# A change to a kernel

A Trainium2 kernel in raw Bass. Each change is traced through the code before it is run; then its result is given, and at the end why.

## The inputs

From the reference program:

~~~python
kernel_name = 'mk_cond_seq_d4_seqx_r8_7ae296'
~~~

The reference program's inputs, by name, type and shape:

~~~text
x: float32 [32, 128, 144]
cond_1152: float32 [32, 144]
L0_cond_g1: float32 [1]
L0_cond_g2: float32 [1]
L0_cond_qkv_w: float32 [432, 144]
L0_cond_qkv_b: float32 [432]
L0_cond_qg: float32 [1]
L0_cond_kg: float32 [1]
L0_cond_proj_w: float32 [144, 144]
L0_cond_proj_b: float32 [144]
L0_cond_fc1_w: float32 [576, 144]
L0_cond_fc1_b: float32 [576]
L0_cond_fc2_w: float32 [144, 576]
L0_cond_fc2_b: float32 [144]
L0_cond_ada_w: float32 [864, 144]
L0_cond_ada_b: float32 [864]
L1_cond_w_qkv: float32 [144, 432]
L1_cond_b_qkv: float32 [432]
L1_cond_w_proj: float32 [144, 144]
L1_cond_b_proj: float32 [144]
L1_cond_w_fc1: float32 [144, 576]
L1_cond_b_fc1: float32 [576]
L1_cond_w_fc2: float32 [576, 144]
L1_cond_b_fc2: float32 [144]
L1_cond_w_ada: float32 [144, 864]
L1_cond_b_ada: float32 [864]
L2_cond_qkv_w: float32 [144, 432]
L2_cond_qkv_b: float32 [432]
L2_cond_out_w: float32 [144, 144]
L2_cond_out_b: float32 [144]
L2_cond_w1: float32 [144, 576]
L2_cond_b1: float32 [576]
L2_cond_w2: float32 [576, 144]
L2_cond_b2: float32 [144]
L2_cond_ada_w: float32 [144, 864]
L2_cond_ada_b: float32 [864]
L3_cond_qkv_w: float32 [144, 432]
L3_cond_qkv_b: float32 [432]
L3_cond_proj_w: float32 [144, 144]
L3_cond_proj_b: float32 [144]
L3_cond_fc1_w: float32 [144, 576]
L3_cond_fc1_b: float32 [576]
L3_cond_fc2_w: float32 [576, 144]
L3_cond_fc2_b: float32 [144]
L3_cond_ada_w: float32 [144, 864]
L3_cond_ada_b: float32 [864]
~~~

## The kernel

This version passes the check below. Parts that the changes do not touch are left out, as marked.

~~~python
from contextlib import ExitStack
import concourse.bass as bass
from concourse import mybir
F32 = mybir.dt.float32
BF16 = mybir.dt.bfloat16
ALU = mybir.AluOpType
ACT = mybir.ActivationFunctionType
AX_X = mybir.AxisListType.X
LAYERS = 4
FLOW = "aaat"
KINDS = "a" * LAYERS
SEQS, TOK, DIM = 32, 128, 144
HEADS = 16
HD = DIM // HEADS
HIDDEN = 4 * DIM
REM = DIM - 128
COPIES = 7
REM_ROWS = COPIES * REM
MID_ROW, LOW_ROW, BIAS_ROW = 64, 96, 48
GB = 4
GT = GB * TOK
H1_BUFS = 3
GROUPS = SEQS // GB
NG = LAYERS * GROUPS
QKM = 96
QKT = 2 * DIM // QKM
FCT = 5
# ... lines 28 to 31 left out
HALF = 64
# ... lines 33 to 38 left out
O_ROW = 96
CH = 4
# ... lines 41 to 77 left out
BANK = {name: use[:2] for name, use in USES.items()}
def uses_of(g):
    J, L, M, P, Q = g + 1, g + 2, g + 3, g - 1, g - 2
# ... lines 81 to 88 left out
    order += [("M0", Q)] + scores[1] + [("OD0", g), ("T1_0", M)]
    order += [("T1_1", M)] + scores[2] + ([] if t else [("V0", J)]) + ([("X0", L), ("X1", L)] if late else [])
# ... lines 91 to 97 stand in the diff
    USE_BEFORE[_use] = _last.get(BANK[_use[0]])
    _last[BANK[_use[0]]] = _use
W_QK, W_V, W_F1 = 0, 2 * DIM, 3 * DIM
# ... lines 101 to 106 stand in the diff
    "n1_stats": GB, "n1_aggr": GB, "n1_var": 3, "n1_rstd": 1, "n1_ready": GB + 1,
    "n2_stats": GB, "n2_aggr": GB, "n2_var": 3, "n2_rstd": 1, "n2_ready": GB + 1,
# ... lines 109 to 130 left out
def blocks_kernel(nc, t, out):
    ctx = ExitStack()
    with ctx:
# ... lines 134 to 138 left out
        w_h = [sb(f"w_h{l}", [128, W_COLS]) for l in range(LAYERS)]
        w_h_rem = [sb(f"w_h_rem{l}", [128, W_COLS], BF16) for l in range(LAYERS)]
        w_o = [sb(f"w_o{l}", [128, DIM]) for l in range(LAYERS)]
        w_o_rem = [sb(f"w_o_rem{l}", [128, DIM]) for l in range(LAYERS)]
        w_f2 = [sb(f"w_f2{l}", [128, FCT, DIM]) for l in range(LAYERS)]
        mod_main = sb("mod_main", [128, LAYERS, 4, SEQS])
        mod_rem = sb("mod_rem", [REM_ROWS, LAYERS, 4, SEQS])
        ident = sb("ident", [128, 128])
# ... lines 147 to 158 left out
        h1T_rem = [sb(f"h1T_rem{i}", [128, GT], BF16) for i in range(H1_BUFS)]
        h2T = sb("h2T", [128, GT])
        h2T_rem = sb("h2T_rem", [128, GT], BF16)
# ... lines 162 to 168 left out
        HALF_STACK = HEADS * GT // 2 // 2
# ... lines 170 to 173 left out
        v_aug = v_room[:, :].rearrange("p (b h r) -> p b h r", b=GB, h=HEADS)
# ... lines 175 to 185 left out
        oT_rem = sb("oT_rem", [128, GT])
        gates = sb("gates", [128, 2, GB, DIM])
        gated = [sb(f"gated{i}", [128, 2, 2 * DIM]) for i in range(2)]
        gelu = sb("gelu", [128, FCT, GT])
        pick = sb("pick", [QKM, QKT, 2 * HEADS])
        spread = sb("spread", [2 * HEADS, 2 * DIM])
        head_gain = sb("head_gain", [2 * HEADS, 1])
        norm_room = sb("norm_room", [128, 2 * HALF_STACK])
        n0 = QKT * GT
# ... lines 195 to 200 left out
        v_mix = sb("v_mix", [128, GB, DIM])
        pad_rows = HALF - MASK_ROW
        pads = h_rest[0:pad_rows, :].bitcast(BF16)
        pad_q, pad_k = pads[:, 0:GT], pads[:, GT:2 * GT]
        mask_q = sb("mask_q", [SAME, GT], BF16)
        table_use = sb("table_use", [1, 3])
        cT = sb("cT", [128, SEQS])
        cT_rem = sb("cT_rem", [REM + 1, SEQS])
        c_exp = sb("c_exp", [128, 2, SEQS])
        c_exp_rem = sb("c_exp_rem", [REM, 2, SEQS])
        silu = sb("silu", [128, SEQS])
        silu_rem = sb("silu_rem", [REM + 1, SEQS])
        w_ada = [stack_room[:, l * 6 * DIM:(l + 1) * 6 * DIM] for l in range(LAYERS)]
        flat = gelu[:, :, :].rearrange("p t n -> p (t n)")
# ... lines 215 to 222 stand in the diff
        w_parts = p_room[:, W_COLS:2 * W_COLS].bitcast(BF16).rearrange("p (i n) -> p i n", i=2)
        copier = sb("copier", [REM + 1, REM_ROWS])
        part_of = sb("part_of", [128, 3])
        gain = sb("gain", [128, 2])
        score_bank = [ps(f"score_bank{i}") for i in range(2)]
        st_bank = [ps(f"st_bank{i}") for i in range(2)]
# ... lines 229 to 235 stand in the diff
        v_dram = nc.dram_tensor("v_dram", [2, GT // 2, DIM], F32, kind="Internal").ap()
# ... lines 237 to 243 stand in the diff
            if name in TOKEN_ONLY:
                g = g - FIRST_TOKEN_GROUP
            value = unit * (n * g + k + 1)
            if value > 0 and g < NG:
                eng.wait_ge(S[name], value)
        def bank_of(use):
            at, i = BANK[use]
            return banks[at][i]
# ... lines 252 to 256 left out
        def pair_of(g, h):
            at = first_seq(g) + 2 * h
# ... lines 259 to 265 left out
        def score_columns(s, g, c, b, j, rows):
            at = c // 2 * HALF
# ... lines 268 to 276 left out
        @block.sync
# ... lines 278 to 303 stand in the diff
                eng.dma_start(gates[:, w, :, :].rearrange("p b n -> p (b n)"), src.partition_broadcast(128))\
                   .then_inc(S[f"gates{w}_loaded"], 16)
            def store_parts(L):
                if not ok(L):
                    return
                for i, (part, ready) in enumerate(((part_high, "qk_high"), (part_mid, "qk_mid"),
# ... lines 310 to 314 left out
                    for s, T, p0, p1 in ((0, 0, 0, QKM), (0, 1, 0, DIM - QKM), (1, 1, DIM - QKM, QKM), (1, 2, 0, QKM)):
                        copies = (Q_PARTS, K_PARTS)[s]
                        at = [c for c in range(len(copies)) if copies[c] == i]
                        step = (at[1] - at[0] if len(at) > 1 else 1) * DIM
                        r = at[0] * DIM + T * QKM + p0 - s * DIM
                        rows = stack_dram[L % 2][s].rearrange("r h n -> (r h) n")
                        if len(at) == 1:
                            eng.dma_start(rows[r:r + p1 - p0, :], part[p0:p1, T, :]).then_inc(S["parts_stored"], 16)
                        else:
                            dst = bass.AP(rows.tensor, rows.offset + r * GT,
                                          [[GT, p1 - p0], [step * GT, len(at)], [1, GT]])
                            src = part[p0:p1, T, :].rearrange("p (o n) -> p o n", o=1)\
                                .broadcast_to([p1 - p0, len(at), GT])
                            eng.dma_start(dst, src).then_inc(S["parts_stored"], 16)
            def load_stack(L):
                if not ok(L):
# ... lines 331 to 338 stand in the diff
                        for s in range(2):
                            for f in range(2):
                                at = f * HEADS // 2 + k * n
                                eng.dma_start(stack[L % 2][s][f * HALF:(f + 1) * HALF, k * n * GT:(k + 1) * n * GT],
                                              stack_dram[L % 2][s, :, at:at + n, :].rearrange("r h n -> r (h n)"))\
# ... lines 344 to 348 left out
                for k, loaded in enumerate(("stack_loaded", "stack_rest_loaded")):
                    for s in range(2):
                        for f in range(2):
                            rows = stage[s][f * HALF:(f + 1) * HALF, :].rearrange("r (h n) -> r h n", h=HEADS)
# ... lines 353 to 355 left out
            def mask_on(L):
                need(eng, "stack_loaded", L - 2, STACK_LOADS - 1)
                need(eng, "stack_rest_loaded", L - 2, STACK_LOADS - 1)
                eng.dma_start(stack_dram[L % 2][0, MASK_ROW:MASK_ROW + SAME], mask_q[:, :]
                              .rearrange("p (o n) -> p o n", o=1).broadcast_to([SAME, HEADS, GT]))\
                   .then_inc(setup["mask_on"], 16)
                eng.wait_ge(setup["mask_on"], 16 * (L - FIRST_TOKEN_GROUP + 1))
# ... lines 363 to 380 left out
            def load_max(g, b):
# ... lines 382 to 387 left out
                for f in range(2):
                    at = f * HALF
                    row = f * HALF + MAX_ROW
                    eng.dma_start(stack[g % 2][0][row:row + 2, :].rearrange("r (h n) -> r h n", n=GT)
                                  [:, :, b * TOK:(b + 1) * TOK], max_T[at:at + HEADS, b, :]).then_inc(S[f"m_loaded{b}"], 16)
            def store_out(g):
                if not ok(g) or layer_of(g) < LAYERS - 1:
                    return
                need(eng, "x_mlp", g, 1)
# ... lines 397 to 406 stand in the diff
                store_values(J)
# ... lines 408 to 426 left out
            eng.wait_ge(setup["out"], 16 * GROUPS)
        @block.gpsimd
        def _(eng):
            eng.memset(ident[:, :], 0.0).then_inc(setup["const"], 1)
            eng.memset(pick[:, :, :], 0.0).then_inc(setup["const"], 1)
            eng.memset(spread[:, :], 0.0).then_inc(setup["const"], 1)
            eng.memset(neg_half[:, :], -0.5).then_inc(setup["const"], 1)
            eng.wait_ge(setup["const"], 4)
            eng.affine_select(out=ident[:, :], in_=ident[:, :], compare_op=ALU.not_equal, fill=1.0,
                              base=0, pattern=[[-1, 128]], channel_multiplier=1).then_inc(setup["const"], 1)
            heads = pick[:, :, :].rearrange("p t (s h) -> p t s h", s=2)
            for a in range(QKM // HEADS):
                eng.affine_select(out=heads, in_=heads, compare_op=ALU.not_equal, fill=1.0, base=-a * HEADS,
                                  pattern=[[0, QKT], [0, 2], [-1, HEADS]], channel_multiplier=1)\
                   .then_inc(setup["const"], 1)
                eng.wait_ge(setup["const"], 6 + a)
            eng.affine_select(out=heads[:, :, 0, :], in_=heads[:, :, 0, :], compare_op=ALU.is_ge, fill=0.0,
                              base=DIM - 1, pattern=[[-QKM, QKT], [0, HEADS]], channel_multiplier=-1)\
               .then_inc(setup["const"], 1)
# ... lines 446 to 452 left out
            eng.tensor_copy(ident_b[:, :], ident[:, :]).then_inc(setup["const"], 1)
            for tile, value in ((max_T[:], 0.0), (max_parts[:], 0.0), (minus_row[:, :], 0.0), (pad_q, 0.0), (mask_q[:, :], 0.0),
                                (pad_k, MASKED)):
                eng.memset(tile, value).then_inc(setup["masks"], 1)
            eng.wait_ge(setup["masks"], 6)
            minus = minus_row[:, :].rearrange("p (f h) -> p f h", f=2)
            for i, first in enumerate((0, HEADS // 2)):
                eng.affine_select(out=minus, in_=minus, compare_op=ALU.not_equal, fill=-1.0, base=-first,
                                  pattern=[[-HALF, 2], [-1, HEADS // 2]], channel_multiplier=1)\
                   .then_inc(setup["masks"], 1)
                eng.wait_ge(setup["masks"], 7 + i)
            for tile, same in ((mask_q[:, :], 1.0), (pad_k, 0.0)):
                cols = tile.rearrange("p (n t) -> p n t", t=SAME)
                eng.affine_select(out=cols, in_=cols, compare_op=ALU.not_equal, fill=same, base=0,
                                  pattern=[[0, GT // SAME], [-1, SAME]], channel_multiplier=1)\
                   .then_inc(setup["masks"], 1)
            eng.wait_ge(setup["masks"], 10)
            eng.affine_select(out=pad_k, in_=pad_k, compare_op=ALU.is_ge, fill=-1.0, base=SAME - 1,
                              pattern=[[0, GT]], channel_multiplier=-1).then_inc(setup["masks"], 1)
            def mods_of(g, i):
# ... lines 473 to 475 left out
                at = first_seq(g)
# ... lines 477 to 481 left out
            def rstd_of(g, i):
                if not ok(g):
                    return
                need(eng, ("n1_var", "n2_var")[i], g, 2)
                need(eng, ("n1_ready", "n2_ready")[i], g - 1, GB - 1)
                eng.tensor_tensor(rstd[i][:, :], var[i][:, :], neg_half[:, :], ALU.pow)\
                   .then_inc(S[("n1_rstd", "n2_rstd")[i]], 1)
# ... lines 489 to 493 left out
            def low(L, T):
# ... lines 495 to 497 left out
                if T == 0:
# ... lines 499 to 507 stand in the diff
                mods_of(P, 1)
                mods_of(M, 0)
                rstd_of(M, 0)
                add_mlp(Q, 0)
                rstd_of(P, 1)
                add_mlp(Q, 1)
                if normed_heads(L):
                    for T in range(QKT):
                        low(L, T)
                if not normed_heads(M):
                    low(M, 0)
            for g in BODIES:
                body(g)
        @block.scalar
        def _(eng):
            eng.wait_ge(setup["c"], 32)
# ... lines 524 to 552 stand in the diff
                eng.activation(table_use[:, 1 + k:2 + k], table_use[:, 0:1], func).then_inc(S[name], 1)
            def modulated(g, i, h):
# ... lines 555 to 558 left out
                if h == 0 and i == 0:
                    need(eng, "v_done", g - H1_BUFS, 1)
# ... lines 561 to 564 left out
                bank = bank_of(("T1_", "T2_")[i] + str(h))
# ... lines 566 to 645 left out
            def copy_o(g, b):
# ... lines 647 to 653 left out
                eng.activation(o_feat[:, b % 2, :], o_bank[b % 2][:, 0:2 * TOK], ACT.Copy).then_inc(S["o_copied"], 1)
            def copy_oT(g, b):
# ... lines 656 to 659 left out
                bank = bank_of(f"OD{b}")
                eng.activation(oT_rem[O_ROW:O_ROW + REM, b * TOK:(b + 1) * TOK],
                               bank[O_ROW:O_ROW + REM, TOK:2 * TOK], ACT.Copy)
                eng.activation(oT[:, b * TOK:(b + 1) * TOK], bank[:, 0:TOK], ACT.Copy).then_inc(S["oT_ready"], 1)
            def gelus(g, tiles):
# ... lines 665 to 667 left out
                for T in tiles:
                    need(eng, "fc1_done", g, T)
# ... lines 670 to 682 stand in the diff
                mixed_values(g, 0)
# ... lines 684 to 735 left out
                if not normed_heads(M):
                    high(M, 0)
                copy_max(J, 1)
            for g in BODIES:
# ... lines 740 to 758 stand in the diff
            eng.memset(silu_rem[:, :], 1.0).then_inc(setup["silu"], 1)
            eng.wait_ge(setup["silu"], 3)
            eng.reciprocal(c_exp[:, 0, :], c_exp[:, 1, :]).then_inc(setup["silu"], 1)
            eng.reciprocal(c_exp_rem[:, 0, :], c_exp_rem[:, 1, :]).then_inc(setup["silu"], 1)
            eng.wait_ge(setup["silu"], 5)
# ... lines 764 to 789 stand in the diff
                for b in range(GB):
# ... lines 791 to 807 left out
            def normalise(g, i):
# ... lines 809 to 813 left out
                for b in range(GB):
                    if layer_of(g) == 0:
                        ins = eng.tensor_scalar(normed[i][:, b, :], rows_of(g, b), rstd[i][:, b:b + 1], None, ALU.mult)
# ... lines 817 to 819 left out
                    ins.then_inc(S[pre + "_ready"], 1)
                need(eng, pre + "_ready", g, GB - 1)
                eng.tensor_copy(normed_last[i][:, :, :].rearrange("p b (o n) -> p b o n", n=REM),
                                normed[i][:, :, 128:DIM].rearrange("p b (o n) -> p b o n", o=1)
                                .broadcast_to([128, GB, COPIES, REM])).then_inc(S[pre + "_ready"], 1)
# ... lines 825 to 920 left out
            def divide(g, b):
# ... lines 922 to 931 left out
                eng.tensor_tensor(o_tok[:, b % 2, :].rearrange("p (i n d) -> p i n d", i=2, d=HD), o[:, :, :, 0:HD],
                                  o_recip[:, b % 2, :].rearrange("p (i n r) -> p i n r", i=2, r=1)
                                  .broadcast_to([128, 2, HEADS // 2, HD]), ALU.mult).then_inc(S["o_normed"], 1)
# ... lines 935 to 942 left out
            def residual(g, h, which):
                if not ok(g):
                    return
                done, gated_name, x_name, use = (
# ... lines 947 to 956 left out
                eng.tensor_tensor(gated[which][:, h, :], bank_of(f"{use}{h}")[:, 0:2 * DIM],
                                  gates[:, which, 2 * h:2 * h + 2, :].rearrange("p b n -> p (b n)"), ALU.mult)\
                   .then_inc(S[gated_name], 1)
            def add_attention(g, h):
                if not ok(g):
# ... lines 962 to 992 stand in the diff
                    if l:
                        ins = eng.tensor_scalar(d[:, :, 1, :], v[:, :, 1, :], 1.0, None, ALU.add)
                    else:
# ... lines 996 to 1011 stand in the diff
                divide(P, 3)
# ... lines 1013 to 1017 left out
                maxima_of(g, 6)
# ... lines 1019 to 1033 stand in the diff
                if late:
                    newton(L)
# ... lines 1036 to 1061 left out
                if ok(M) and not (late and normed_heads(M)):
                    mid_or_raw(M, 0)
                order(J, 3)
                residual(g, 0, 0)
                divide(g, 2)
                add_attention(g, 0)
# ... lines 1068 to 1073 stand in the diff
        def _(eng):
            turn = iter([use for g in BODIES for use in uses_of(g)])
            def take(use, g):
                assert next(turn) == (use, g), (use, g)
                before = USE_BEFORE[use, g]
                if before is not None:
# ... lines 1080 to 1104 stand in the diff
                need(eng, ("n1_ready", "n2_ready")[i], g, GB)
                bank = take(("T1_", "T2_")[i] + str(h), g)
                for b in (0, 1):
                    src = normed[i][:, 2 * h + b, :]
                    eng.transpose(bank[:, b * 256:b * 256 + TOK], src[:, 0:128], ident[:, :])
                    ins = eng.transpose(bank[0:REM_ROWS, b * 256 + TOK:(b + 1) * 256],
                                        normed_last[i][:, 2 * h + b, :], ident[:, :])
                ins.then_inc(S[("t1_done", "t2_done")[i]], 1)
            def queries_keys(L, T):
# ... lines 1114 to 1118 left out
                bank = take(f"Q{T}", L)[0:QKM, :]
# ... lines 1120 to 1123 left out
            def head_norms(L):
                bank = take("N", L)
                for T in range(QKT):
                    need(eng, "qk_sq", L, T)
                    ins = eng.matmul(bank[0:2 * HEADS, :], pick[:, T, :], qk_sq[:, T, :], start=T == 0, stop=T == QKT - 1)
                ins.then_inc(S["norm_done"], 1)
# ... lines 1130 to 1235 left out
            def project(g, h):
# ... lines 1237 to 1241 left out
                for b in range(2):
# ... lines 1243 to 1245 left out
                    ins = eng.matmul(o, oT_rem[:, tok], w_o_rem[l][:, :], start=False, stop=True)
                ins.then_inc(S["proj_done"], 1)
            def up(g, tiles):
# ... lines 1249 to 1259 left out
                for o, cols in parts:
                    eng.matmul(o, w_h_rem[l][:, cols], h2T_rem[:, :], start=False, stop=True).then_inc(S["fc1_done"], 1)
            def down(g, h):
                if not ok(g):
                    return
                bank = take(f"M{h}", g)
                l = layer_of(g)
                for b in (2 * h, 2 * h + 1):
                    o = bank[:, (b % 2) * DIM:(b % 2 + 1) * DIM]
                    for T in range(FCT):
                        need(eng, "gelu_ready", g, T)
                        k = 128 if T < FCT - 1 else FCM[T] + 1
# ... lines 1272 to 1285 stand in the diff
                shifted_scores(g, 0)
                weighted_values(P, 7)
# ... lines 1288 to 1293 stand in the diff
                scores(g, 5)
                o_to_tokens(P, 3)
                if flow_is(g, "a"):
                    values(g, 1)
# ... lines 1298 to 1303 stand in the diff
                weighted_values(g, 1)
# ... lines 1305 to 1325 left out
                flip_rows(M, 0, 0)
# ... lines 1327 to 1332 stand in the diff
                    values(J, 0)
# ... lines 1334 to 1345 left out
                shifted_scores(g, 7)
# ... lines 1347 to 1361 stand in the diff
    import concourse.bacc as bacc
# ... lines 1363 to 1371 left out
    part_of = np.zeros((128, 3), np.float32)
    for part, rows in enumerate(((0, MID_ROW, LOW_ROW), (REM, MID_ROW + REM), (2 * REM,))):
# ... lines 1374 to 1400 left out
~~~

## The check

Each version is built for the chip and then run in the instruction-level simulator with its race detector on. The run must end, and the outputs must be finite and agree with the reference within bounds. A version can fail by a data race, a semaphore race, a deadlock, NaN or inf, wrong values, a read of memory that it has not written, or a refusal by the build. The simulator fills memory that was never written with NaN and refuses most reads of bytes that still belong to an earlier tile.

## Change 1, to the kernel above

~~~diff
--- before.py
+++ after.py
@@ -91,7 +91,8 @@
     order += ([] if late else scores[3]) + [("mT0", J), ("OD1", g)] + (scores[3] if late else [])
     order += [("M1", Q)] + ([("X2", L)] if late else []) + [("Q0", M), ("PJ0", g)] + scores[4] + [("mT1", J)]
     return [(name, of) for name, of in order if ok(of)]
-BODIES = range(-3, NG + 3)
+FIRST = -3
+BODIES = range(FIRST, NG + 3)
 USE_BEFORE = {}
 _last = {}
 for _use in [use for g in BODIES for use in uses_of(g)]:
@@ -101,6 +102,9 @@
 W_COLS = 3 * DIM + HIDDEN
 ONES = 10
 CONSTS = 4 + 1 + QKM // HEADS + 2 + 1 + 1
+X_LOADS = (GB, GB, 2 * GB, SEQS - 4 * GB)
+SPLITS = 7
+MODS = 2
 MASKS = 6 + 2 + 3
 PER_GROUP = {
     "exp_table": 1, "gelu_table": 1,
@@ -215,8 +219,8 @@
         gate_rows = flat[0:SEQS, 0:LAYERS * 2 * DIM].rearrange("b (l n) -> b l n", l=LAYERS)
         w_ada_rem = [norm_room[0:REM + 1, l * 6 * DIM:(l + 1) * 6 * DIM] for l in range(LAYERS - 1)]
         w_ada_rem.append(flat[0:REM + 1, LAYERS * 2 * DIM:(LAYERS * 2 + 6) * DIM])
-        n1 = n0 + 4 * GT
-        mod_last = norm_room[0:REM + 1, n1:n1 + GT].rearrange("p (l i b) -> p l i b", l=LAYERS, i=4)
+        mix_flat = v_mix[:, :, :].rearrange("p b n -> p (b n)")
+        mod_last = mix_flat[0:REM + 1, 0:GT].rearrange("p (l i b) -> p l i b", l=LAYERS, i=4)
         stage_room = stack_room[:, 2 * HALF_STACK:4 * HALF_STACK]
         w_stage = [stage_room[:, l * W_COLS:(l + 1) * W_COLS] for l in range(LAYERS)]
         w_rest = p_room[:, 0:W_COLS]
@@ -229,7 +233,11 @@
         o_bank = [ps(f"o_bank{i}") for i in range(2)]
         lin = [ps(f"lin{i}") for i in range(2)]
         banks = {"lin": lin, "score": score_bank}
-        mod_banks = (lin, score_bank, st_bank, o_bank)
+        shift_banks = [score_bank[0][:, 0:256], st_bank[0][:, 0:256], st_bank[0][:, 256:512], st_bank[1][:, 0:256]]
+        gate_places = {(0, w): score_bank[1][0:SEQS, w * DIM:(w + 1) * DIM] for w in range(2)}
+        for i, place in enumerate((l, w) for l in range(1, LAYERS) for w in range(2)):
+            gate_places[place] = o_bank[i // 3][0:SEQS, i % 3 * DIM:(i % 3 + 1) * DIM]
+        copied_banks = (score_bank[0][0:REM_ROWS, 256:256 + 128], st_bank[0][0:REM_ROWS, 0:(LAYERS - 1) * 128])
         lin_b = [lin[i][:, :].bitcast(BF16) for i in range(2)]
         stack_dram = [nc.dram_tensor(f"stack_dram{i}", [2, HALF, HEADS, GT], BF16, kind="Internal").ap() for i in range(2)]
         gates_dram = nc.dram_tensor("gates_dram", [LAYERS, 2, SEQS, DIM], F32, kind="Internal").ap()
@@ -237,7 +245,7 @@
         S = {name: ctx.enter_context(nc.semaphore(name)) for name in [*PER_GROUP, *PER_GROUP_DMA]}
         setup = {name: ctx.enter_context(nc.semaphore("set_" + name)) for name in (
             "x", "weights_first", "weights", "stage_clear", "part_of", "staged0", "staged1", "staged2", "staged3", "split", "c", "ada0", "ada1", "ada2", "ada3", "gain", "const", "ones",
-            "c_exp", "silu", "mods_done", "mods_kept", "gates_kept", "gates_stored", "picks", "pads", "masks", "mask_on", "out")}
+            "c_exp", "silu", "mods_done", "mods_copied", "mods_kept", "gates_kept", "gates_stored", "picks", "pads", "masks", "mask_on", "out")}
         block = ctx.enter_context(nc.Block())
         def need(eng, name, g, k):
             unit, n = (1, PER_GROUP[name]) if name in PER_GROUP else (16, PER_GROUP_DMA[name])
@@ -278,26 +286,57 @@
         def _(eng):
             eng.dma_start(cT[:, :], t["cT"][0:128, :]).then_inc(setup["c"], 16)
             eng.dma_start(cT_rem[0:REM, :], t["cT"][128:DIM, :]).then_inc(setup["c"], 16)
-            for l in range(LAYERS):
+            def load_ada(l):
                 eng.dma_start(w_ada[l], t[f"ada{l}"][0:128, :]).then_inc(setup[f"ada{l}"], 16)
                 eng.dma_start(w_ada_rem[l], t[f"ada{l}"][128:DIM + 1, :]).then_inc(setup[f"ada{l}"], 16)
+            def load_stage(l):
+                for r in (0, MID_ROW):
+                    src = t[f"h_w{l}"][128:DIM, :].rearrange("(o r) n -> o r n", o=1).broadcast_to([3, REM, W_COLS])
+                    eng.dma_start(w_stage[l][r:r + 3 * REM, :], src).then_inc(setup[f"staged{l}"], 16)
+                eng.dma_start(w_stage[l][BIAS_ROW:BIAS_ROW + 3, :], t[f"h_w{l}"][DIM, :].partition_broadcast(3))\
+                   .then_inc(setup[f"staged{l}"], 16)
+            def load_weights(l):
+                done = setup["weights" if l else "weights_first"]
+                eng.dma_start(w_h[l][:, :], t[f"h_w{l}"][0:128, :]).then_inc(done, 16)
+                eng.dma_start(w_o[l][:, :], t[f"o_w{l}"][0:128, :]).then_inc(done, 16)
+                eng.dma_start(w_o_rem[l][O_ROW:O_ROW + REM + 1, :], t[f"o_w{l}"][128:DIM + 1, :]).then_inc(done, 16)
+                eng.dma_start(w_f2[l][:, 0:4, :], t[f"f2_w{l}"][0:512, :].rearrange("(t p) n -> p t n", p=128))\
+                   .then_inc(done, 16)
+                eng.dma_start(w_f2[l][0:65, 4, :], t[f"f2_w{l}"][512:HIDDEN + 1, :]).then_inc(done, 16)
+            load_ada(0)
+            eng.wait_ge(setup["stage_clear"], 2)
+            load_stage(0)
             for i, name in enumerate(("g1", "g2")):
                 eng.dma_start(gain[:, i:i + 1], t[name].partition_broadcast(128)).then_inc(setup["gain"], 16)
             for i, name in enumerate(("qg", "kg")):
                 eng.dma_start(head_gain[i * HEADS:(i + 1) * HEADS, :], t[name].partition_broadcast(HEADS))\
                    .then_inc(setup["gain"], 16)
+            load_ada(1)
+            load_ada(2)
+            load_weights(0)
+            load_ada(3)
+            eng.wait_ge(setup["stage_clear"], 1 + LAYERS + 1)
+            load_stage(1)
+            load_stage(2)
+            load_stage(3)
             eng.wait_ge(setup["masks"], MASKS)
             for i in range(2):
                 for s, pad in ((0, pad_q), (1, pad_k)):
                     eng.dma_start(stack_dram[i][s, MASK_ROW:HALF], pad.rearrange("p (o n) -> p o n", o=1)
                                   .broadcast_to([pad_rows, HEADS, GT])).then_inc(setup["pads"], 16)
-            eng.wait_ge(setup["gates_kept"], LAYERS)
-            eng.dma_start(gates_dram.rearrange("l w b n -> b (l w) n"), gate_rows[:, :, :].rearrange(
-                "b l (w n) -> b (l w) n", w=2)).then_inc(setup["gates_stored"], 16)
-            eng.wait_ge(setup["gates_stored"], 16)
+            def store_gates(l0, l1, kept):
+                eng.wait_ge(setup["gates_kept"], kept)
+                for l in range(l0, l1):
+                    eng.dma_start(gates_dram[l].rearrange("w b n -> b w n"), gate_rows[:, l, :]
+                                  .rearrange("b (w n) -> b w n", w=2)).then_inc(setup["gates_stored"], 16)
+            store_gates(0, 1, 1)
+            for l in range(1, LAYERS):
+                load_weights(l)
             def load_gates(g, w):
                 if not ok(g):
                     return
+                if g == 0:
+                    eng.wait_ge(setup["gates_stored"], 16 * LAYERS)
                 need(eng, ("proj_gated", "mlp_gated")[w], g - 1, 1)
                 at = first_seq(g)
                 src = gates_dram[layer_of(g), w, at:at + GB].rearrange("b n -> (b n)")
@@ -331,8 +370,11 @@
                     return
                 need(eng, "parts_stored", L, LAST_STORE)
                 if flow_of(L) == "a":
+                    if L == 0:
+                        eng.wait_ge(setup["pads"], 64)
+                        eng.wait_ge(setup["mods_done"], MODS * LAYERS)
                     if L == 1:
-                        eng.wait_ge(setup["split"], 7 * LAYERS)
+                        eng.wait_ge(setup["split"], SPLITS * LAYERS)
                     need(eng, "st_done", L - 2, STEPS - 1)
                     n = HEADS // 4
                     for k, loaded in enumerate(("stack_loaded", "stack_rest_loaded")):
@@ -397,10 +439,10 @@
                 at = first_seq(g)
                 eng.dma_start(out[at:at + GB].rearrange("b t d -> t b d"), x[:, at:at + GB, :])\
                    .then_inc(setup["out"], 16)
-            eng.wait_ge(setup["pads"], 64)
-            eng.wait_ge(setup["mods_done"], LAYERS)
             def body(g):
                 J, L = g + 1, g + 2
+                if g == 0:
+                    store_gates(1, LAYERS, 3)
                 if L in (FIRST_TOKEN_GROUP, FIRST_TOKEN_GROUP + 1):
                     mask_on(L)
                 load_max(g, 2)
@@ -499,9 +541,11 @@
                     need(eng, "parts_stored", L - 1, LAST_STORE)
                 eng.tensor_tensor(part_low[:, T, :], qk_rest[:, T, :], part_mid[:, T, :], ALU.subtract)\
                    .then_inc(S["qk_low"], 1)
-            eng.wait_ge(setup["mods_kept"], 2 * LAYERS + 1)
+            eng.wait_ge(setup["mods_kept"], 3)
             def body(g):
                 J, L, M, P, Q = g + 1, g + 2, g + 3, g - 1, g - 2
+                if g == 0:
+                    eng.wait_ge(setup["mods_kept"], 2 * LAYERS + 2)
                 if not normed_heads(L):
                     low(L, 1)
                     low(L, 2)
@@ -524,29 +568,20 @@
             eng.activation(c_exp[:, 0, :], cT[:, :], ACT.Exp, scale=-1.0).then_inc(setup["c_exp"], 1)
             eng.activation(c_exp_rem[:, 0, :], cT_rem[0:REM, :], ACT.Exp, scale=-1.0)\
                .then_inc(setup["c_exp"], 1)
-            for h in range(4):
-                n = SEQS // 4
-                eng.dma_start(x[:, h * n:(h + 1) * n, :], t["x"][h * n:(h + 1) * n].rearrange("b t d -> t b d"))\
-                   .then_inc(setup["x"], 16)
-            eng.dma_start(part_of[:, :], t["part_of"]).then_inc(setup["part_of"], 16)
-            eng.wait_ge(setup["stage_clear"], 1 + LAYERS)
-            for l in range(LAYERS):
-                for r in (0, MID_ROW):
-                    src = t[f"h_w{l}"][128:DIM, :].rearrange("(o r) n -> o r n", o=1).broadcast_to([3, REM, W_COLS])
-                    eng.dma_start(w_stage[l][r:r + 3 * REM, :], src).then_inc(setup[f"staged{l}"], 16)
-                eng.dma_start(w_stage[l][BIAS_ROW:BIAS_ROW + 3, :], t[f"h_w{l}"][DIM, :].partition_broadcast(3))\
-                   .then_inc(setup[f"staged{l}"], 16)
-                done = setup["weights" if l else "weights_first"]
-                eng.dma_start(w_h[l][:, :], t[f"h_w{l}"][0:128, :]).then_inc(done, 16)
-                eng.dma_start(w_o[l][:, :], t[f"o_w{l}"][0:128, :]).then_inc(done, 16)
-                eng.dma_start(w_o_rem[l][O_ROW:O_ROW + REM + 1, :], t[f"o_w{l}"][128:DIM + 1, :]).then_inc(done, 16)
-                eng.dma_start(w_f2[l][:, 0:4, :], t[f"f2_w{l}"][0:512, :].rearrange("(t p) n -> p t n", p=128))\
-                   .then_inc(done, 16)
-                eng.dma_start(w_f2[l][0:65, 4, :], t[f"f2_w{l}"][512:HIDDEN + 1, :]).then_inc(done, 16)
-            for l in range(LAYERS):
-                eng.wait_ge(setup["mods_done"], l + 1)
-                eng.activation(gate_rows[:, l, :], mod_banks[l][1][0:SEQS, 0:2 * DIM], ACT.Copy if l else ACT.Tanh)\
-                   .then_inc(setup["gates_kept"], 1)
+            at = 0
+            for n in X_LOADS:
+                eng.dma_start(x[:, at:at + n, :], t["x"][at:at + n].rearrange("b t d -> t b d")).then_inc(setup["x"], 16)
+                if at == 0:
+                    eng.dma_start(part_of[:, :], t["part_of"]).then_inc(setup["part_of"], 16)
+                at += n
+            eng.wait_ge(setup["mods_done"], MODS)
+            eng.activation(gate_rows[:, 0, :], score_bank[1][0:SEQS, 0:2 * DIM], ACT.Tanh).then_inc(setup["gates_kept"], 1)
+            def keep_gates():
+                eng.wait_ge(setup["mods_done"], MODS * LAYERS)
+                rows = flat[0:SEQS, 2 * DIM:LAYERS * 2 * DIM]
+                for i in range(2):
+                    eng.activation(rows[:, i * 3 * DIM:(i + 1) * 3 * DIM], o_bank[i][0:SEQS, 0:3 * DIM], ACT.Copy)\
+                       .then_inc(setup["gates_kept"], 1)
             def first_use(name, g, func):
                 need(eng, name, g - 1, 0)
                 k = ("exp_table", "gelu_table").index(name)
@@ -670,13 +705,16 @@
                     m = FCM[T]
                     eng.activation(gelu[0:m, T, :], bank_of(f"F{T}")[0:m, :], GELU[layer_of(g)])\
                        .then_inc(S["gelu_ready"], 1)
-            eng.wait_ge(setup["gates_stored"], 16)
-            eng.wait_ge(setup["ones"], ONES)
-            eng.wait_ge(setup["const"], CONSTS)
-            eng.wait_ge(setup["masks"], MASKS)
             def body(g):
                 J, L, M, P, Q = g + 1, g + 2, g + 3, g - 1, g - 2
                 late, early = normed_heads(L), not normed_heads(L)
+                if g == -1:
+                    eng.wait_ge(setup["ones"], ONES)
+                    eng.wait_ge(setup["masks"], MASKS)
+                if g == 0:
+                    keep_gates()
+                if g == 2:
+                    eng.wait_ge(setup["gates_stored"], 16 * LAYERS)
                 exponentials(g, 0)
                 copy_o(P, 3)
                 copy_oT(P, 2)
@@ -740,19 +778,8 @@
                 body(g)
         @block.vector
         def _(eng):
-            eng.memset(stage_room[:, :], 0.0).then_inc(setup["stage_clear"], 1)
-            for l in range(LAYERS):
-                eng.memset(w_o_rem[l][:, :], 0.0).then_inc(setup["stage_clear"], 1)
-            eng.memset(oT_rem[0:O_ROW, :], 0.0).then_inc(setup["ones"], 1)
-            for buf in (*h1T_rem, h2T_rem, oT_rem[O_ROW:128]):
-                eng.memset(buf[:, :], 1.0).then_inc(setup["ones"], 1)
-            eng.memset(gelu[64:128, FCT - 1, :], 1.0).then_inc(setup["ones"], 1)
-            eng.memset(table_use[:, :], 0.0).then_inc(setup["ones"], 1)
-            eng.memset(v_aug[:, :, :, :], 0.0).then_inc(setup["ones"], 1)
-            eng.wait_ge(setup["ones"], 9)
-            for f in range(2):
-                n, c = HEADS // 2, f * 16 + HD
-                eng.memset(v_aug[:, :, f * n:(f + 1) * n, c:c + 1], 1.0).then_inc(setup["ones"], 1)
+            eng.memset(w_stage[0], 0.0).then_inc(setup["stage_clear"], 1)
+            eng.memset(w_o_rem[0][:, :], 0.0).then_inc(setup["stage_clear"], 1)
             eng.wait_ge(setup["c_exp"], 2)
             eng.tensor_scalar(c_exp[:, 1, :], c_exp[:, 0, :], 1.0, None, ALU.add).then_inc(setup["silu"], 1)
             eng.tensor_scalar(c_exp_rem[:, 1, :], c_exp_rem[:, 0, :], 1.0, None, ALU.add).then_inc(setup["silu"], 1)
@@ -764,26 +791,44 @@
             eng.tensor_tensor(silu[:, :], cT[:, :], c_exp[:, 0, :], ALU.mult).then_inc(setup["silu"], 1)
             eng.tensor_tensor(silu_rem[0:REM, :], cT_rem[0:REM, :], c_exp_rem[:, 0, :], ALU.mult)\
                .then_inc(setup["silu"], 1)
-            eng.wait_ge(setup["gain"], 64)
-            eng.wait_ge(setup["const"], CONSTS)
-            eng.tensor_scalar(gain[:, :], gain[:, :], float(DIM) ** 0.5, None, ALU.mult).then_inc(setup["picks"], 1)
-            eng.tensor_scalar(spread[:, :], spread[:, :], head_gain[:, 0:1], float(HD) ** 0.5, ALU.mult, ALU.mult)\
-               .then_inc(setup["picks"], 1)
-            eng.tensor_copy(copier[:, :].rearrange("p (o n) -> p o n", n=REM), ident[0:REM + 1, 0:REM]
-                            .rearrange("p (o n) -> p o n", o=1).broadcast_to([REM + 1, COPIES, REM]))\
-               .then_inc(setup["picks"], 1)
-            for w, value in ((0, 1.0), (1, 0.0)):
-                eng.memset(mod_last.rearrange("p l (i w) b -> p l i w b", w=2)[:, :, :, w, :], value)\
+            eng.memset(stage_room[:, W_COLS:LAYERS * W_COLS], 0.0).then_inc(setup["stage_clear"], 1)
+            for l in range(1, LAYERS):
+                eng.memset(w_o_rem[l][:, :], 0.0).then_inc(setup["stage_clear"], 1)
+            for buf in (*h1T_rem, h2T_rem):
+                eng.memset(buf[:, :], 1.0).then_inc(setup["ones"], 1)
+            def more_ones():
+                eng.memset(oT_rem[0:O_ROW, :], 0.0).then_inc(setup["ones"], 1)
+                eng.memset(oT_rem[O_ROW:128, :], 1.0).then_inc(setup["ones"], 1)
+                eng.memset(gelu[64:128, FCT - 1, :], 1.0).then_inc(setup["ones"], 1)
+                eng.memset(table_use[:, :], 0.0).then_inc(setup["ones"], 1)
+                eng.memset(v_aug[:, :, :, :], 0.0).then_inc(setup["ones"], 1)
+                eng.wait_ge(setup["ones"], 9)
+                for f in range(2):
+                    n, c = HEADS // 2, f * 16 + HD
+                    eng.memset(v_aug[:, :, f * n:(f + 1) * n, c:c + 1], 1.0).then_inc(setup["ones"], 1)
+            def picks():
+                eng.wait_ge(setup["gain"], 64)
+                eng.wait_ge(setup["const"], CONSTS)
+                eng.tensor_scalar(gain[:, :], gain[:, :], float(DIM) ** 0.5, None, ALU.mult).then_inc(setup["picks"], 1)
+                eng.tensor_scalar(spread[:, :], spread[:, :], head_gain[:, 0:1], float(HD) ** 0.5, ALU.mult, ALU.mult)\
                    .then_inc(setup["picks"], 1)
-            eng.wait_ge(setup["picks"], 5)
-            eng.tensor_copy(copier[:, BIAS_ROW:BIAS_ROW + 3], ident[0:REM + 1, REM:REM + 1].broadcast_to([REM + 1, 3]))\
-               .then_inc(setup["picks"], 1)
+                eng.tensor_copy(copier[:, :].rearrange("p (o n) -> p o n", n=REM), ident[0:REM + 1, 0:REM]
+                                .rearrange("p (o n) -> p o n", o=1).broadcast_to([REM + 1, COPIES, REM]))\
+                   .then_inc(setup["picks"], 1)
+                for w, value in ((0, 1.0), (1, 0.0)):
+                    eng.memset(mod_last.rearrange("p l (i w) b -> p l i w b", w=2)[:, :, :, w, :], value)\
+                       .then_inc(setup["picks"], 1)
+                eng.wait_ge(setup["picks"], 5)
+                eng.tensor_copy(copier[:, BIAS_ROW:BIAS_ROW + 3], ident[0:REM + 1, REM:REM + 1].broadcast_to([REM + 1, 3]))\
+                   .then_inc(setup["picks"], 1)
             def statistics(g, i):
                 if not ok(g):
                     return
                 pre = ("n1", "n2")[i]
                 if i == 0:
                     need(eng, "x_mlp", g - GROUPS, 1)
+                    if g < GROUPS:
+                        eng.wait_ge(setup["x"], 16 * (1, 2, 3, 3, 4, 4, 4, 4)[g])
                 else:
                     need(eng, "x_attn", g, 1)
                 need(eng, pre + "_ready", g - 1, GB - 1)
@@ -962,31 +1007,35 @@
                     return
                 need(eng, "proj_gated", g, h)
                 eng.tensor_tensor(pair_of(g, h), pair_of(g, h), gated[0][:, h, :], ALU.add).then_inc(S["x_attn"], 1)
-            eng.wait_ge(setup["x"], 64)
-            eng.wait_ge(setup["part_of"], 16)
-            for l in range(LAYERS):
+            def split_high(l):
+                n = SPLITS * l
+                eng.wait_ge(setup["part_of"], 16)
                 eng.wait_ge(setup[f"staged{l}"], 48)
                 if l:
-                    eng.wait_ge(setup["split"], 7 * l)
+                    eng.wait_ge(setup["split"], n)
                 eng.tensor_copy(w_parts[:, 0, :], w_stage[l]).then_inc(setup["split"], 1)
-                eng.wait_ge(setup["split"], 7 * l + 1)
+                eng.wait_ge(setup["split"], n + 1)
                 eng.tensor_tensor(w_rest, w_stage[l], w_parts[:, 0, :], ALU.subtract).then_inc(setup["split"], 1)
                 eng.tensor_scalar(w_h_rem[l][:, :], w_parts[:, 0, :], part_of[:, 0:1], None, ALU.mult)\
                    .then_inc(setup["split"], 1)
-                eng.wait_ge(setup["split"], 7 * l + 3)
+            def split_mid(l):
+                n = SPLITS * l
+                eng.wait_ge(setup["split"], n + 3)
                 eng.tensor_copy(w_parts[:, 1, :], w_rest).then_inc(setup["split"], 1)
-                eng.wait_ge(setup["split"], 7 * l + 4)
+                eng.wait_ge(setup["split"], n + 4)
                 eng.tensor_tensor(w_rest, w_rest, w_parts[:, 1, :], ALU.subtract).then_inc(setup["split"], 1)
                 eng.scalar_tensor_tensor(out=w_h_rem[l][:, :], in0=w_parts[:, 1, :], scalar=part_of[:, 1:2],
                                          in1=w_h_rem[l][:, :], op0=ALU.mult, op1=ALU.add)\
                    .then_inc(setup["split"], 1)
-                eng.wait_ge(setup["split"], 7 * l + 6)
+            def split_low(l):
+                eng.wait_ge(setup["split"], SPLITS * l + 6)
                 eng.scalar_tensor_tensor(out=w_h_rem[l][:, :], in0=w_rest, scalar=part_of[:, 2:3],
                                          in1=w_h_rem[l][:, :], op0=ALU.mult, op1=ALU.add)\
                    .then_inc(setup["split"], 1)
-                eng.wait_ge(setup["mods_done"], l + 1)
-                for main, n, bank in ((mod_main, 128, mod_banks[l][0][:, 0:128]),
-                                      (mod_last[0:REM], REM, mod_banks[l][0][0:REM, 128:256])):
+            def keep_mods(l):
+                eng.wait_ge(setup["mods_done"], MODS * l + 1)
+                for main, n, bank in ((mod_main, 128, shift_banks[l][:, 0:128]),
+                                      (mod_last[0:REM], REM, shift_banks[l][0:REM, 128:256])):
                     v = bank.rearrange("p (i w b) -> p i w b", i=2, w=2)
                     d = main[:, l, :, :].rearrange("p (i w) b -> p i w b", w=2)
                     eng.tensor_copy(d[:, :, 0, :], v[:, :, 0, :])
@@ -996,16 +1045,20 @@
                         eng.tensor_scalar(d[:, 0, 1, :], v[:, 0, 1, :], 1.0, gain[0:n, 0:1], ALU.add, ALU.mult)
                         ins = eng.tensor_scalar(d[:, 1, 1, :], v[:, 1, 1, :], 1.0, gain[0:n, 1:2], ALU.add, ALU.mult)
                     ins.then_inc(setup["mods_kept"], 1)
-            eng.wait_ge(setup["mods_done"], LAYERS + 1)
-            eng.tensor_copy(mod_rem[:, :, :, :].rearrange("p l i b -> p (l i b)"), lin[0][0:REM_ROWS, :])\
-               .then_inc(setup["mods_kept"], 1)
-            eng.wait_ge(setup["mods_kept"], 2 * LAYERS + 1)
-            eng.wait_ge(setup["pads"], 64)
+            def keep_copied(l0, l1, i):
+                eng.wait_ge(setup["mods_copied"], i + 1)
+                eng.tensor_copy(mod_rem[:, l0:l1, :, :].rearrange("p l i b -> p (l i b)"), copied_banks[i])\
+                   .then_inc(setup["mods_kept"], 1)
             def body(g):
                 J, L, M, P, Q = g + 1, g + 2, g + 3, g - 1, g - 2
                 late = normed_heads(L)
+                if g == -2:
+                    split_mid(1)
                 if ok(L):
                     mid_or_raw(L, 1)
+                if g == -2:
+                    split_low(1)
+                    keep_mods(1)
                 if normed_heads(J) and late:
                     mid(J, 2)
                 maxima_of(g, 5)
@@ -1019,15 +1072,34 @@
                 statistics(M, 0)
                 maxima_of(g, 7)
                 split_max(g, 3)
+                if g == FIRST:
+                    picks()
+                    split_high(0)
+                    split_mid(0)
+                    split_low(0)
+                    keep_mods(0)
+                if g == -1:
+                    split_high(2)
+                    split_mid(2)
                 if late:
                     norm_floor(L)
                 residual(P, 1, 0)
                 add_attention(P, 1)
+                if g == -1:
+                    split_low(2)
+                    split_high(3)
+                    split_mid(3)
                 maxima_of(J, 0)
                 divide(g, 0)
                 normalise(M, 0)
+                if g == FIRST:
+                    keep_copied(0, 1, 0)
+                    split_high(1)
+                    more_ones()
                 order(J, 1)
                 residual(Q, 0, 1)
+                if g == -1:
+                    split_low(3)
                 if late:
                     newton_square(L)
                 maxima_of(J, 1)
@@ -1068,6 +1140,10 @@
                 maxima_of(J, 4)
                 if late and normed_heads(M):
                     mid(L, 1)
+                if g == -1:
+                    keep_mods(2)
+                    keep_mods(3)
+                    keep_copied(1, LAYERS, 1)
             for g in BODIES:
                 body(g)
         @block.tensor
@@ -1080,25 +1156,35 @@
                     _, _, name, k = USES[before[0]]
                     need(eng, name, before[1], k)
                 return bank_of(use)
-            eng.wait_ge(setup["silu"], 7)
-            for l in range(LAYERS):
+            def shifts_of(l, rows):
                 eng.wait_ge(setup[f"ada{l}"], 32)
-                shifts, rows = mod_banks[l]
-                for j, k in enumerate((0, 1, 3, 4)):
+                bank = shift_banks[l]
+                for j in rows:
+                    k = (0, 1, 3, 4)[j]
                     for m, c0, c1 in ((128, 0, k * DIM), (REM, 128, k * DIM + 128)):
-                        o = shifts[0:m, c0 + j * SEQS:c0 + (j + 1) * SEQS]
+                        o = bank[0:m, c0 + j * SEQS:c0 + (j + 1) * SEQS]
                         eng.matmul(o, w_ada[l][:, c1:c1 + m], silu[:, :], start=True, stop=False)
-                        eng.matmul(o, w_ada_rem[l][:, c1:c1 + m], silu_rem[:, :], start=False, stop=True)
+                        ins = eng.matmul(o, w_ada_rem[l][:, c1:c1 + m], silu_rem[:, :], start=False, stop=True)
+                if j == 3:
+                    ins.then_inc(setup["mods_done"], 1)
+            def gates_of(l):
                 for w in range(2):
-                    o = rows[0:SEQS, w * DIM:(w + 1) * DIM]
+                    o = gate_places[l, w]
                     c1 = (2 + 3 * w) * DIM
                     eng.matmul(o, silu[:, :], w_ada[l][:, c1:c1 + DIM], start=True, stop=False)
                     ins = eng.matmul(o, silu_rem[:, :], w_ada_rem[l][:, c1:c1 + DIM], start=False, stop=True)
                 ins.then_inc(setup["mods_done"], 1)
-            eng.wait_ge(setup["mods_kept"], 2 * LAYERS)
-            eng.wait_ge(setup["picks"], 6)
-            eng.matmul(lin[0][0:REM_ROWS, :], copier[:, :], mod_last[:, :, :, :].rearrange("p l i b -> p (l i b)"),
-                       start=True, stop=True).then_inc(setup["mods_done"], 1)
+            def copy_mods(l0, l1, i, kept):
+                eng.wait_ge(setup["mods_kept"], kept)
+                eng.wait_ge(setup["picks"], 6)
+                eng.matmul(copied_banks[i], copier[:, :], mod_last[:, l0:l1, :, :].rearrange("p l i b -> p (l i b)"),
+                           start=True, stop=True).then_inc(setup["mods_copied"], 1)
+            eng.wait_ge(setup["silu"], 7)
+            shifts_of(0, range(4))
+            gates_of(0)
+            shifts_of(1, range(4))
+            gates_of(1)
+            copy_mods(0, 1, 0, 2)
             def flip_rows(g, i, h):
                 if not ok(g):
                     return
@@ -1272,14 +1358,7 @@
                         ins = eng.matmul(o, gelu[0:k, T, b * TOK:(b + 1) * TOK], w_f2[l][0:k, T, :], start=T == 0,
                                          stop=T == FCT - 1)
                 ins.then_inc(S["fc2_done"], 1)
-            eng.wait_ge(setup["weights_first"], 16 * 5)
-            eng.wait_ge(setup["split"], 7)
-            eng.wait_ge(setup["mods_kept"], 2 * LAYERS + 1)
-            eng.wait_ge(setup["gates_kept"], LAYERS)
-            eng.wait_ge(setup["ones"], ONES)
             eng.wait_ge(setup["const"], CONSTS)
-            eng.wait_ge(setup["picks"], 6)
-            eng.wait_ge(setup["masks"], MASKS)
             def body(g):
                 J, L, M, P, Q = g + 1, g + 2, g + 3, g - 1, g - 2
                 late, tokens = normed_heads(L), flow_is(J, "t")
@@ -1288,6 +1367,8 @@
                 flip_rows(Q, 1, 0)
                 flip_o(P, 2)
                 queries_keys(L, 1)
+                if g == -2:
+                    shifts_of(3, range(2))
                 flip_rows(Q, 1, 1)
                 shifted_scores(g, 1)
                 weighted_values(g, 0)
@@ -1298,6 +1379,8 @@
                 if tokens:
                     values(J, 0)
                 queries_keys(L, 2)
+                if g == -2:
+                    shifts_of(3, range(2, 4))
                 flip_o(P, 3)
                 flip_max(g, 2)
                 shifted_scores(g, 2)
@@ -1327,6 +1410,10 @@
                 shifted_scores(g, 5)
                 weighted_values(g, 4)
                 flip_rows(M, 0, 1)
+                if g == FIRST:
+                    shifts_of(2, range(4))
+                if g == -2:
+                    gates_of(3)
                 scores(J, 2)
                 o_to_tokens(g, 1)
                 if flow_is(J, "a"):
@@ -1347,15 +1434,29 @@
                 weighted_values(g, 6)
                 if late:
                     spread_norms(L, 2)
+                if g == FIRST:
+                    eng.wait_ge(setup["weights_first"], 16 * 5)
+                    eng.wait_ge(setup["split"], SPLITS)
+                    eng.wait_ge(setup["ones"], H1_BUFS + 1)
+                    eng.wait_ge(setup["mods_kept"], 3)
+                    eng.wait_ge(setup["gates_kept"], 1)
                 queries_keys(M, 0)
+                if g == FIRST:
+                    gates_of(2)
                 project(g, 0)
                 o_to_tokens(g, 2)
                 scores(J, 4)
                 flip_max(J, 1)
             for g in BODIES:
+                if g == -1:
+                    eng.wait_ge(setup["masks"], MASKS)
                 if g == 0:
+                    copy_mods(1, LAYERS, 1, 2 * LAYERS + 1)
+                    eng.wait_ge(setup["ones"], ONES)
                     eng.wait_ge(setup["weights"], 16 * 5 * (LAYERS - 1))
-                    eng.wait_ge(setup["split"], 7 * LAYERS)
+                    eng.wait_ge(setup["split"], SPLITS * LAYERS)
+                    eng.wait_ge(setup["mods_kept"], 2 * LAYERS + 2)
+                    eng.wait_ge(setup["gates_kept"], 3)
                 body(g)
 def kernel(**inputs):
     import numpy as np
~~~

### Trace

1. The diff, in order.
- `FIRST = -3`; `X_LOADS` = (4, 4, 8, 16), `SPLITS` 7 and `MODS` 2 are added.
- `mod_last` moves from `norm_room` to `v_mix`.
- `mod_banks` gives way to `shift_banks`, `gate_places` and `copied_banks`, in `score_bank`, `st_bank` and `o_bank`.
- Semaphore `mods_copied` is added.
- Sync: ada loads are reordered, and the stage and weight loads move here from scalar; gates are stored in two parts; `load_stack(0)` gains waits.
- Gpsimd: the wait before the bodies drops to `mods_kept` >= 3, and body 0 waits for 10.
- Scalar: new x loads, `gate_rows` for layer 0 kept first, `keep_gates` at g = 0.
- Vector: clears are split; `picks`, the splits, `keep_mods` and `keep_copied` move into the bodies.
- Tensor: shifts and gates are split over the prologue and bodies -3 and -2; `copy_mods` is split; the waits move.

2. Clears against loads. Vector increments `stage_clear` for `w_stage[0]` and `w_o_rem[0]`, giving 2, then once for columns 1008..4032 and three times for `w_o_rem`, giving 6. Sync waits for 2 before `load_stage(0)` and for `1 + LAYERS + 1` = 6 before `load_stage(1)`. `load_weights(0)` follows the first wait and `load_weights(1..3)` the second. Does vector reach 6 without sync? It needs `c_exp` 2, which needs only the `c` loads that sync issues first. This closes.

3. Counts of `ones`. H1_BUFS + 1 = 4 from `h1T_rem` and `h2T_rem`; `more_ones` adds 5, making 9, then 2. That is 11 by this count unless the list is taken again. The added five are `oT_rem` low, `oT_rem` high, `gelu`, `table_use` and `v_aug`: 4 + 5 = 9, plus 2 = 11. The old code gave 1 + (3 + 1 + 1) + 1 + 1 + 1 = 9, plus 2 = 11, with `ONES = 10`. Thus a wait for 10 may pass before the last memset in both versions by semaphore value alone. The two closing memsets run on one in-order queue, and the old waits for `mods_kept` came after both; the new tensor wait for `mods_kept` 10 at g = 0 also follows both on vector. Scalar waits for 10 at g = -1; its later printed use of `table_use` is covered by 9. No certain failure comes from this.

4. x loads. The prefixes are 4, 8, 16 and 32 sequences. Groups 0..7 wait for loads (1, 2, 3, 3, 4, 4, 4, 4), which cover 4, 8, 16, 16 and then 32 sequences. Each DMA adds 16, but four share the semaphore `x`. The Trainium skill's page on DMA warns that two DMAs in flight sharing one semaphore can satisfy an intermediate count before the earlier one has landed: `x` >= 16 can be made partly of increments from the second load. This is a possible fault at group 0. Whether the check reports it depends on execution reaching a judgement there; it is not a certain one on every schedule.

5. Mods prologue on tensor. `shifts_of(0)` and `gates_of(0)` bring `mods_done` to 2, and layer 1 brings it to 4. Then `copy_mods(0, 1, 0, 2)` waits for `mods_kept` 2 and `picks` 6. Vector in body -3 runs `picks()` (3 + 2 + 1 = 6), the three split parts of layer 0, and `keep_mods(0)`, whose loop of two increments `mods_kept` to 2. `keep_mods(0)` needs `mods_done` 1, met. So tensor can issue the copy, and `mods_copied` becomes 1.

6. Who brings `mods_kept` from 2 to 3, and what stands before it? The only next increment is `keep_copied(0, 1, 0)` on vector. The vector text in body -3 is, in order: `statistics(M, 0)`, `picks()`, `split_high(0)`, `split_mid(0)`, `split_low(0)`, `keep_mods(0)`, later `normalise(M, 0)`, and only then `keep_copied(0, 1, 0)`. Here M = g + 3 = 0, so group 0 is real and `normalise(0, 0)` is not skipped.

7. What does `normalise(0, 0)` need? For layer 0 it issues `eng.tensor_scalar(normed[i][:, b, :], rows_of(g, b), rstd[i][:, b:b + 1], None, ALU.mult)`. It reads `rstd[0]`. The writer is gpsimd's `rstd_of`: `eng.tensor_tensor(rstd[i][:, :], var[i][:, :], neg_half[:, :], ALU.pow)` with an increment of `n1_rstd`. The needs at the head of `normalise` are left out, but this read crosses engines, and the passing version has no printed ordering for it except a wait on `n1_rstd`.

8. When does gpsimd reach `rstd_of(M, 0)` for M = 0? It is in gpsimd's body -3. Ahead of all bodies gpsimd now executes `eng.wait_ge(setup["mods_kept"], 3)`. So gpsimd stands at value 2 and waits for 3. Vector stands in `normalise(0, 0)` for `n1_rstd` 1, which gpsimd has not issued. Value 3 comes only from `keep_copied`, behind `normalise` on vector's in-order queue.

9. Can another increment give the third? `keep_mods(1)` sits in body -2, `keep_mods(2)` and `keep_mods(3)` in body -1, and the second `keep_copied` follows them. The total 2 + 1 + 2 + 2 + 2 + 1 = 10 equals `2 * LAYERS + 2`, and the tensor's 9 equals `2 * LAYERS + 1`, so no unseen increment is hidden. In the old code `mods_kept` reached 9 before vector entered any body, which is why the gpsimd wait was harmless there. The cycle is gpsimd on vector and vector on gpsimd.

10. Remaining places. `load_stack(0)` waits for `mods_done` 8 before overwriting `w_ada`; `gates_of(3)` in body -2 gives it. Gate kept counts are 1 and 3, as waited. `w_ada_rem[2]` in `norm_room` and `mod_last` in `v_mix` rest on left-out lines for their later writers. Apart from the gate count of 1, none of these is reached once body -3 stops.

11. Forecast. The shared `x` count is a possible fault of order. The cycle of steps 6 to 9 holds on every schedule: gpsimd needs `mods_kept` 3 before its first `rstd`, and vector needs that `rstd` before giving 3. The run is expected to stop in body -3 with tensor also waiting for `mods_kept` 3.

Verdict before the run: it deadlocks (chance of passing: 5 in 100).

### Result

The version failed with a semaphore race.

~~~text
SemaphoreRace: DVE (I-7263) waits for semaphore $175 set_x >= 16, which can be met by Activation (I-2386) (incremented it to 16) and also by Activation (I-2390) (incremented it to 64): on hardware the wait may pass after either.
~~~

## Why change 1 failed

Another version passed the same check. Against the failing version:

~~~diff
--- before.py
+++ after.py
@@ -244,7 +244,7 @@
         v_dram = nc.dram_tensor("v_dram", [2, GT // 2, DIM], F32, kind="Internal").ap()
         S = {name: ctx.enter_context(nc.semaphore(name)) for name in [*PER_GROUP, *PER_GROUP_DMA]}
         setup = {name: ctx.enter_context(nc.semaphore("set_" + name)) for name in (
-            "x", "weights_first", "weights", "stage_clear", "part_of", "staged0", "staged1", "staged2", "staged3", "split", "c", "ada0", "ada1", "ada2", "ada3", "gain", "const", "ones",
+            "x0", "x1", "x2", "x3", "weights_first", "weights", "stage_clear", "part_of", "staged0", "staged1", "staged2", "staged3", "split", "c", "ada0", "ada1", "ada2", "ada3", "gain", "const", "ones",
             "c_exp", "silu", "mods_done", "mods_copied", "mods_kept", "gates_kept", "gates_stored", "picks", "pads", "masks", "mask_on", "out")}
         block = ctx.enter_context(nc.Block())
         def need(eng, name, g, k):
@@ -541,9 +541,11 @@
                     need(eng, "parts_stored", L - 1, LAST_STORE)
                 eng.tensor_tensor(part_low[:, T, :], qk_rest[:, T, :], part_mid[:, T, :], ALU.subtract)\
                    .then_inc(S["qk_low"], 1)
-            eng.wait_ge(setup["mods_kept"], 3)
             def body(g):
                 J, L, M, P, Q = g + 1, g + 2, g + 3, g - 1, g - 2
+                if g == FIRST:
+                    rstd_of(M, 0)
+                    eng.wait_ge(setup["mods_kept"], 3)
                 if g == 0:
                     eng.wait_ge(setup["mods_kept"], 2 * LAYERS + 2)
                 if not normed_heads(L):
@@ -551,7 +553,8 @@
                     low(L, 2)
                 mods_of(P, 1)
                 mods_of(M, 0)
-                rstd_of(M, 0)
+                if g > FIRST:
+                    rstd_of(M, 0)
                 add_mlp(Q, 0)
                 rstd_of(P, 1)
                 add_mlp(Q, 1)
@@ -569,8 +572,8 @@
             eng.activation(c_exp_rem[:, 0, :], cT_rem[0:REM, :], ACT.Exp, scale=-1.0)\
                .then_inc(setup["c_exp"], 1)
             at = 0
-            for n in X_LOADS:
-                eng.dma_start(x[:, at:at + n, :], t["x"][at:at + n].rearrange("b t d -> t b d")).then_inc(setup["x"], 16)
+            for i, n in enumerate(X_LOADS):
+                eng.dma_start(x[:, at:at + n, :], t["x"][at:at + n].rearrange("b t d -> t b d")).then_inc(setup[f"x{i}"], 16)
                 if at == 0:
                     eng.dma_start(part_of[:, :], t["part_of"]).then_inc(setup["part_of"], 16)
                 at += n
@@ -828,7 +831,7 @@
                 if i == 0:
                     need(eng, "x_mlp", g - GROUPS, 1)
                     if g < GROUPS:
-                        eng.wait_ge(setup["x"], 16 * (1, 2, 3, 3, 4, 4, 4, 4)[g])
+                        eng.wait_ge(setup[f"x{(0, 1, 2, 2, 3, 3, 3, 3)[g]}"], 16)
                 else:
                     need(eng, "x_attn", g, 1)
                 need(eng, pre + "_ready", g - 1, GB - 1)
~~~

The scalar engine issues four x loads, and each ends in `.then_inc(setup["x"], 16)`. The old `eng.wait_ge(setup["x"], 64)` asked for all of them. The change instead waits for `16 * (1, 2, 3, 3, 4, 4, 4, 4)[g]`, so group 0 asks for 16.

In body -3, M is 0, and `statistics(M, 0)` issues that wait. Counting `part_of` after the first x load, five DMAs are issued, which fits I-2386 as the first load and I-2390 as the last. Nothing waits between them, so the last load's increment can come first and meet 16. The message gives exactly this pair for `set_x >= 16`.

The deciding rule is in both the message and the Trainium skill's page on DMA. A semaphore shared by DMAs in flight does not say, at an intermediate count, which one has landed.

The repair names `x0` to `x3`, increments `setup[f"x{i}"]`, and waits for a full 16 on the load that covers the group. This cures the race. Group 1 needs only `x1`, and vector has already passed `x0` for group 0.

A chip could be harmed too. By the skill, partial increments of later loads can fill the count, so statistics may read sequences that have not arrived (not run).

The trace in hindsight. Step 4 found the race, with the second load where the message names the last, but called it "a possible fault" and left open whether the check would report it. The race detector judges which increments can meet a wait, so no unlucky schedule is needed. Step 11 then ranked the cycle first. Step 6 had itself listed `statistics(M, 0)` ahead of `picks()` and `normalise(M, 0)`, so vector meets the `set_x` wait before the place of the supposed stop.

The cycle of steps 6 to 9 is likely real, but no run shows it. The passing version removes it: `rstd_of(M, 0)` now precedes `eng.wait_ge(setup["mods_kept"], 3)` in the first body, with `if g > FIRST:` guarding the later call.

Step 7 speaks of a wait on `n1_rstd` in the passing version as printed. The head of `normalise` is left out, so only the read of `rstd` is shown. The wait on `n1_rstd` was therefore inferred, not shown. Step 11 also misplaces tensor: `flip_rows(M, 0, 0)` stands before its wait for `mods_kept` 3 in body -3 and needs `n1_ready` of group 0, which the stalled `normalise(0, 0)` would not have given, so in such a stop tensor would not reach the `mods_kept` wait.

To carry over. When one wait for the total of several unordered DMAs is split into waits for partial totals, check that each load has its own semaphore, or that every increment a wait does not count is ordered after that wait or after the increments it counts. When a fault of this kind and a deadlock are both found, compare where the same queue meets each.
